# A change to a kernel

A Trainium2 kernel in Tile for eight cores. Each change is traced through the code before it is run; then its result is given, and at the end why.

## The inputs

From the reference program:

~~~python
kernel_name = 'mk_seq_postln_d1_jaxref_r8_eb6085'
_drawn_inputs = setup_float32
def setup_float32(seed: int=0):
    np.random.seed(seed)
    _w = jnp.asarray
    def _L0_attn_setup():
        import jax, jax.numpy as jnp
        import numpy as np
        MAX_DIST = 8
        GUIDANCE_WEIGHT = 0.4
        EPS_MAG = 1e-06
        EPS_COS = 1e-08
        EPS_WSUM = 1e-08
        key = jax.random.key(0)
        k1, k2 = jax.random.split(key)
        embeddings = jax.random.normal(k1, (4, 256, 128), dtype=jnp.float32)
        guidance_trajectories = jax.random.normal(k2, (64, 128), dtype=jnp.float32)
        return {'embeddings': embeddings, 'guidance_trajectories': guidance_trajectories}
    _L0_attn_in = _L0_attn_setup()
    def _L0_ffn_setup():
        import jax, jax.numpy as jnp
        import numpy as np
        B, S, D, F, E = (4, 256, 128, 512, 8)
        LN_EPS = 1e-05
        key = jax.random.key(0)
        ks = jax.random.split(key, 6)
        sc = 0.02
        return {'x': jax.random.normal(ks[0], (B, S, D), dtype=jnp.float32), 'Wr': jax.random.normal(ks[1], (D, E), dtype=jnp.float32) * sc, 'br': jnp.zeros((E,), jnp.float32), 'ln_g': jnp.ones((D,), jnp.float32), 'ln_b': jnp.zeros((D,), jnp.float32), 'W1': jax.random.normal(ks[2], (E, D, F), dtype=jnp.float32) * sc, 'b1': jnp.zeros((E, F), jnp.float32), 'W2': jax.random.normal(ks[3], (E, F, D), dtype=jnp.float32) * sc, 'b2': jnp.zeros((E, D), jnp.float32)}
    _L0_ffn_in = _L0_ffn_setup()
    _d = {'L0_attn_embeddings': _L0_attn_in['embeddings'], 'L0_attn_guidance_trajectories': _L0_attn_in['guidance_trajectories'], 'L0_ffn_Wr': _L0_ffn_in['Wr'], 'L0_ffn_br': _L0_ffn_in['br'], 'L0_ffn_ln_g': _L0_ffn_in['ln_g'], 'L0_ffn_ln_b': _L0_ffn_in['ln_b'], 'L0_ffn_W1': _L0_ffn_in['W1'], 'L0_ffn_b1': _L0_ffn_in['b1'], 'L0_ffn_W2': _L0_ffn_in['W2'], 'L0_ffn_b2': _L0_ffn_in['b2']}
    _x0 = _d['L0_attn_embeddings']
    _d['L0_attn_embeddings'] = jax.random.normal(jax.random.fold_in(jax.random.key(0), 1), (16, 256, 128), dtype=_x0.dtype)
    del _x0
    return _d
def setup_float32(seed=0):
    import zlib
    import numpy as np
    out = dict(_drawn_inputs(seed))
    spreads = {'L0_ffn_br': (0.0, 0.376),
     'L0_ffn_ln_g': (1.0, 0.6),
     'L0_ffn_ln_b': (0.0, 0.8),
     'L0_ffn_b1': (0.0, 0.8),
     'L0_ffn_b2': (0.0, 0.463)}
    factors = {'L0_ffn_Wr': 2.717, 'L0_ffn_W1': 4.831, 'L0_ffn_W2': 3.854}
    for name, (base, spread) in spreads.items():
        noise = np.random.default_rng([zlib.crc32(name.encode()), seed]).standard_normal(out[name].shape)
        drawn = base * np.exp(spread * noise) if base else spread * noise
        out[name] = jnp.asarray(drawn.astype(out[name].dtype))
    for name, factor in factors.items():
        out[name] = (out[name] * factor).astype(out[name].dtype)
    return out
def setup_inputs():
    return {k: jnp.asarray(v).astype(jnp.bfloat16) for k, v in setup_float32(0).items()}
~~~

## The kernel

This version passes the check below.

~~~python
import numpy as np
import ml_dtypes
from concourse import mybir
import concourse.bass as bass
from concourse.libnrt import logical_to_physical_core_id, PhysicalAddress, get_dma_mask_from_physical
F32 = mybir.dt.float32
BF = mybir.dt.bfloat16
U32 = mybir.dt.uint32
ACT = mybir.ActivationFunctionType
ALU = mybir.AluOpType
AX = mybir.AxisListType
def input_shard_spec():
    return {"L0_attn_embeddings": (("core_a", "core_b", "hbm"), None, None)}
def _consts():
    bf = ml_dtypes.bfloat16
    eye = np.eye(128, dtype=np.float32)
    shift = np.zeros((128, 128), np.float32)
    for p in range(127):
        shift[p + 1, p] = 1.0
    at = np.zeros((256, 256), np.float32)
    rs = np.ones(256, np.float32)
    for s in range(1, 256):
        w = min(s, 8)
        rs[s] = 10.0 * (w - 1) if w > 1 else 10.0
        for k in range(w):
            at[s - w + k, s] = (w - 1) + 9 * k if w > 1 else 1.0
    a = at.reshape(128, 2, 128, 2).transpose(0, 1, 3, 2).reshape(128, 512)
    cb = np.concatenate([eye, -eye, shift, a], 1).astype(bf)
    cf = (1e-8 * rs.reshape(128, 2)).astype(np.float32)
    cf = np.concatenate([cf, np.tile(np.arange(8, dtype=np.float32), (128, 1))], 1)
    return cb, cf
def kernel(tc, ins, outs):
    nc = tc.nc
    x, g = ins["L0_attn_embeddings"], ins["L0_attn_guidance_trajectories"]
    out = outs[0]
    V, S, T, P = nc.vector, nc.scalar, nc.tensor, nc.gpsimd
    cb_np, cf_np = _consts()
    cb_d = nc.inline_tensor(cb_np, name="cb")
    cf_d = nc.inline_tensor(cf_np, name="cf")
    with (
        tc.sbuf_pool(name="k", bufs=1) as k,
        tc.sbuf_pool(name="w", bufs=2) as w,
        tc.psum_pool(name="pa", bufs=3) as pa,
        tc.psum_pool(name="ph", bufs=3) as ph,
        tc.psum_pool(name="py", bufs=2) as py,
    ):
        xt = k.tile([128, 2, 2, 128], BF, name="xt")
        nc.sync.dma_start(out=xt[:], in_=x.rearrange("b (p j) d -> p b j d", j=2))
        gsb = k.tile([64, 128], BF, name="gsb")
        nc.scalar.dma_start(out=gsb[:], in_=g[:, :])
        cb = k.tile([128, 896], BF, name="cb_sb")
        nc.scalar.dma_start(out=cb[:], in_=cb_d[:])
        cf = k.tile([128, 10], F32, name="cf_sb")
        nc.scalar.dma_start(out=cf[:], in_=cf_d[:])
        wr = k.tile([128, 8], BF, name="wr")
        nc.sync.dma_start(out=wr[:], in_=ins["L0_ffn_Wr"][:, :])
        brb = k.tile([128, 8], BF, name="brb")
        nc.scalar.dma_start(out=brb[:], in_=ins["L0_ffn_br"].rearrange("(o e) -> o e", o=1).broadcast_to([128, 8]))
        lg = k.tile([128, 2], BF, name="lg")
        nc.sync.dma_start(out=lg[:, 0:1], in_=ins["L0_ffn_ln_g"].rearrange("(p o) -> p o", o=1))
        nc.sync.dma_start(out=lg[:, 1:2], in_=ins["L0_ffn_ln_b"].rearrange("(p o) -> p o", o=1))
        b1 = k.tile([128, 8, 4], BF, name="b1")
        nc.sync.dma_start(out=b1[:], in_=ins["L0_ffn_b1"].rearrange("e (p c) -> p e c", c=4))
        b2 = k.tile([1, 8, 128], BF, name="b2")
        nc.sync.dma_start(out=b2[:], in_=ins["L0_ffn_b2"].rearrange("(o e) d -> o e d", o=1))
        w1 = k.tile([128, 8, 512], BF, name="w1")
        w2 = k.tile([128, 8, 4, 128], BF, name="w2")
        for q in range(2):
            nc.sync.dma_start(out=w1[:, 4 * q:4 * q + 4, :], in_=ins["L0_ffn_W1"][4 * q:4 * q + 4].rearrange("e d f -> d e f"))
            nc.sync.dma_start(out=w2[:, 4 * q:4 * q + 4], in_=ins["L0_ffn_W2"][4 * q:4 * q + 4].rearrange("e (p c) d -> p e c d", c=4))
        ident, nident, shift = cb[:, 0:128], cb[:, 128:256], cb[:, 256:384]
        at = cb[:, 384:896].rearrange("p (a j q) -> p a j q", a=2, j=2)
        epsr, iota8 = cf[:, 0:2], cf[:, 2:10]
        lgf = k.tile([128, 2], F32, name="lgf")
        V.tensor_copy(lgf[:], lg[:])
        b1f = k.tile([128, 8, 4], F32, name="b1f")
        V.tensor_copy(b1f[:], b1[:])
        brf = k.tile([128, 8], F32, name="brf")
        V.tensor_copy(brf[:], brb[:])
        mh = k.tile([128, 8], F32, name="mh")
        P.memset(mh[:], -0.5)
        ones = k.tile([128, 128], BF, name="ones")
        P.memset(ones[:], 1.0)
        every = k.tile([128, 2, 8, 256], BF, name="every")
        P.memset(every[:, :, 1:, :], 0.0)
        xTs = k.tile([128, 2, 2, 132], BF, name="xTs")
        P.memset(xTs[:, :, 0, 128:132], 0.0)
        junk = k.tile([128, 512], F32, name="junk")
        gss = k.tile([64, 2], F32, name="gss")
        S.activation(junk[0:64, 0:128], gsb[:], ACT.Square, accum_out=gss[:, 0:1])
        V.tensor_scalar(gss[:, 0:1], gss[:, 0:1], 1e-16, None, ALU.max)
        P.tensor_tensor(gss[:, 1:2], gss[:, 0:1], mh[0:64, 0:1], ALU.pow)
        gn = k.tile([64, 256], BF, name="gn")
        V.tensor_scalar(gn[:, 0:128], gsb[:], gss[:, 1:2], None, ALU.mult)
        ptg = pa.tile([128, 1024], BF, name="ptg", tag="A")
        T.transpose(ptg[:, 0:64], gn[:, 0:128], ident[0:64, 0:64])
        T.transpose(ptg[:, 64:128], gsb[:], ident[0:64, 0:64])
        gw = k.tile([128, 2, 72], BF, name="gw")
        gT = k.tile([128, 64], BF, name="gT")
        V.tensor_copy(gw[:, 0, 0:64], ptg[:, 0:64])
        V.tensor_copy(gw[:, 0, 64:72], wr[:])
        V.tensor_scalar(gw[:, 1, :], gw[:, 0, :], -1.0, None, ALU.mult)
        V.tensor_copy(gT[:], ptg[:, 64:128])
        psg = pa.tile([128, 512], F32, name="psg", tag="A")
        T.matmul(psg[0:64, 0:8], lhsT=gT[:], rhs=wr[:], start=True, stop=True)
        T.matmul(psg[:, 16:24], lhsT=ones[:], rhs=wr[:], start=True, stop=True)
        g4 = k.tile([64, 137], BF, name="g4")
        V.tensor_scalar(g4[:, 0:128], gsb[:], 0.4, None, ALU.mult)
        V.memset(g4[:, 128:129], 0.0)
        V.tensor_scalar(g4[:, 129:137], psg[0:64, 0:8], 0.4, None, ALU.mult)
        cw = k.tile([128, 8], F32, name="cw")
        V.tensor_scalar(cw[:], psg[:, 16:24], -1.0, None, ALU.mult)
        for h in range(2):
            pt = pa.tile([128, 1024], BF, name="pt", tag="A")
            for j in range(2):
                T.transpose(pt[:, 128 * j:128 * j + 128], xt[:, h, j, :], ident)
            V.tensor_copy(xTs[:, h, :, 0:128], pt[:, 0:256].rearrange("p (j q) -> p j q", j=2))
            pd = pa.tile([128, 512], F32, name="pd", tag="A")
            dif = pd[:, 0:256].rearrange("p (j d) -> p j d", j=2)
            for j in range(2):
                T.matmul(dif[:, j], lhsT=nident, rhs=xt[:, h, j, :], start=True, stop=False)
                T.matmul(dif[:, j], lhsT=(shift if j else ident), rhs=xt[:, h, 1 - j, :], start=False, stop=True)
            po = pa.tile([128, 512], F32, name="po", tag="A")
            dots = po[:, 0:144].rearrange("p (j c) -> p j c", j=2)
            for j in range(2):
                hi = xTs[:, h, 1, 0:128] if j == 0 else xTs[:, h, 0, 1:129]
                T.matmul(dots[:, j], lhsT=hi, rhs=gw[:, 0, :], start=True, stop=False)
                T.matmul(dots[:, j], lhsT=xTs[:, h, j, 0:128], rhs=gw[:, 1, :], start=False, stop=True)
            ss = w.tile([128, 2], F32, name="ss")
            for j in range(2):
                S.activation(junk[:, 0:128], dif[:, j], ACT.Square, accum_out=ss[:, j:j + 1])
            sc = w.tile([128, 2], F32, name="sc")
            V.tensor_scalar(sc[:], ss[:], 1e-19, None, ALU.max)
            iv = w.tile([128, 2], F32, name="iv")
            P.tensor_tensor(iv[:], sc[:], mh[:, 0:2], ALU.pow)
            mag = w.tile([128, 2], F32, name="mag")
            V.tensor_tensor(mag[:], ss[:], iv[:], ALU.mult)
            c = w.tile([128, 2], F32, name="c")
            S.activation(c[:], mag[:], ACT.Tanh, scale=2.0)
            inv = w.tile([128, 2], F32, name="inv")
            V.scalar_tensor_tensor(inv[:], ss[:], 1e-12, iv[:], ALU.is_gt, ALU.mult)
            cs = w.tile([128, 2], F32, name="cs")
            V.scalar_tensor_tensor(cs[:], c[:], 0.6, inv[:], ALU.mult, ALU.mult)
            cn = w.tile([128, 2, 137], BF, name="cn")
            for j in range(2):
                S.activation(cn[:, j, 0:128], dif[:, j], ACT.Copy, scale=cs[:, j:j + 1])
                V.tensor_scalar(cn[:, j, 129:137], dots[:, j, 64:72], cs[:, j:j + 1], None, ALU.mult)
            V.tensor_copy(cn[:, :, 128], c[:])
            nm = w.tile([128, 2], F32, name="nm")
            V.tensor_reduce(nm[:], dots[:, :, 0:64], AX.X, ALU.max, negate=True)
            i2 = w.tile([128, 2], F32, name="i2")
            V.tensor_scalar(i2[:], inv[:], 2.0, None, ALU.mult)
            bi = w.tile([128, 2], F32, name="bi")
            V.tensor_tensor(bi[:], nm[:], i2[:], ALU.mult)
            ex = w.tile([128, 2, 64], F32, name="ex")
            den = w.tile([128, 2], F32, name="den")
            for j in range(2):
                S.activation(ex[:, j], dots[:, j, 0:64], ACT.Exp, bias=bi[:, j:j + 1], scale=i2[:, j:j + 1], accum_out=den[:, j:j + 1])
            rd = w.tile([128, 2], F32, name="rd")
            V.reciprocal(rd[:], den[:])
            q = w.tile([128, 2], F32, name="q")
            V.tensor_tensor(q[:], rd[:], c[:], ALU.mult)
            Q = w.tile([128, 2, 64], BF, name="Q")
            for j in range(2):
                V.tensor_scalar(Q[:, j], ex[:, j], q[:, j:j + 1], None, ALU.mult)
            pn = pa.tile([128, 512], F32, name="pn", tag="A")
            num = pn[:, 0:274].rearrange("p (j c) -> p j c", j=2)
            xw = pn[:, 288:304].rearrange("p (j c) -> p j c", j=2)
            paq = pa.tile([128, 512], F32, name="paq", tag="A")
            for a in range(2):
                T.matmul(paq[0:64, 0:256], lhsT=Q[:, a], rhs=at[:, a].rearrange("p j q -> p (j q)"), start=(a == 0), stop=(a == 1))
            aq = w.tile([64, 2, 128], BF, name="aq")
            S.copy(aq[:], paq[0:64, 0:256].rearrange("p (j q) -> p j q", j=2))
            for j in range(2):
                T.matmul(xw[:, j], lhsT=xTs[:, h, j, 0:128], rhs=wr[:], start=True, stop=True, skip_group_check=True)
                T.matmul(num[:, j], lhsT=at[:, 0, j], rhs=cn[:, 0], start=True, stop=False, skip_group_check=True)
                T.matmul(num[:, j], lhsT=at[:, 1, j], rhs=cn[:, 1], start=False, stop=False, skip_group_check=True)
                T.matmul(num[:, j], lhsT=aq[:, j], rhs=g4[:], start=False, stop=True, skip_group_check=True)
            rw = w.tile([128, 2], F32, name="rw")
            V.tensor_tensor(rw[:], num[:, :, 128], epsr, ALU.max)
            V.reciprocal(rw[:], rw[:])
            z = w.tile([128, 2, 128], F32, name="z")
            zw = w.tile([128, 2, 8], F32, name="zw")
            st = w.tile([128, 2, 6], F32, name="st")
            mv = w.tile([128, 2, 2], F32, name="mv")
            for j in range(2):
                V.scalar_tensor_tensor(z[:, j], num[:, j, 0:128], rw[:, j:j + 1], xt[:, h, j, :], ALU.mult, ALU.add)
                V.bn_stats(st[:, j], z[:, j])
                V.bn_aggr(mv[:, j], st[:, j])
            xws = w.tile([128, 2, 8], F32, name="xws")
            V.tensor_copy(xws[:], xw)
            for j in range(2):
                V.scalar_tensor_tensor(zw[:, j], num[:, j, 129:137], rw[:, j:j + 1], xws[:, j], ALU.mult, ALU.add)
                V.scalar_tensor_tensor(zw[:, j], cw[:], mv[:, j, 0:1], zw[:, j], ALU.mult, ALU.add)
            vv = w.tile([128, 2, 2], F32, name="vv")
            V.tensor_scalar(vv[:, 0], mv[:, :, 1], 1e-5, None, ALU.add)
            V.tensor_scalar(vv[:, 1], mv[:, :, 1], 1.0 + 1e-5, 1e-10, ALU.mult, ALU.add)
            rr = w.tile([128, 2, 2], F32, name="rr")
            P.tensor_tensor(rr[:], vv[:], mh[:, 0:4].rearrange("p (a b) -> p a b", a=2), ALU.pow)
            x1 = w.tile([128, 2, 128], F32, name="x1")
            xn = w.tile([128, 2, 128], BF, name="xn")
            lo = w.tile([128, 2, 8], F32, name="lo")
            for j in range(2):
                V.tensor_scalar(xn[:, j], z[:, j], mv[:, j, 0:1], rr[:, 1, j:j + 1], ALU.subtract, ALU.mult)
                V.tensor_scalar(x1[:, j], z[:, j], mv[:, j, 0:1], rr[:, 0, j:j + 1], ALU.subtract, ALU.mult)
                V.scalar_tensor_tensor(lo[:, j], zw[:, j], rr[:, 0, j:j + 1], brf[:], ALU.mult, ALU.add)
            m8 = w.tile([128, 2, 8], F32, name="m8")
            x8 = w.tile([128, 2, 8], U32, name="x8")
            oh = w.tile([128, 2, 8], F32, name="oh")
            el = w.tile([128, 2, 8], F32, name="el")
            gd = w.tile([128, 2], F32, name="gd")
            ngm = w.tile([128, 2], F32, name="ngm")
            xi = w.tile([128, 2], F32, name="xi")
            for j in range(2):
                V.max(m8[:, j], lo[:, j])
                V.max_index(x8[:, j], m8[:, j], lo[:, j])
            V.tensor_copy(xi[:], x8[:, :, 0])
            V.tensor_scalar(ngm[:], m8[:, :, 0], -1.0, None, ALU.mult)
            for j in range(2):
                V.tensor_scalar(oh[:, j], iota8, xi[:, j:j + 1], None, ALU.is_equal)
                S.activation(el[:, j], lo[:, j], ACT.Exp, bias=ngm[:, j:j + 1], accum_out=gd[:, j:j + 1])
            gate = w.tile([128, 2], F32, name="gate")
            V.reciprocal(gate[:], gd[:])
            og = w.tile([128, 2, 8], F32, name="og")
            for j in range(2):
                V.tensor_scalar(og[:, j], oh[:, j], gate[:, j:j + 1], None, ALU.mult)
            pxn = pa.tile([128, 1024], BF, name="pxn", tag="A")
            for j in range(2):
                T.transpose(pxn[:, 128 * j:128 * j + 128], xn[:, j], ident)
            xnT = w.tile([128, 256], BF, name="xnT")
            V.tensor_scalar(xnT[:], pxn[:, 0:256], lgf[:, 0:1], lgf[:, 1:2], ALU.mult, ALU.add)
            for e in range(8):
                yp = py.tile([128, 512], F32, name="yp")
                y = yp[:, 0:256].rearrange("p (j d) -> p j d", j=2)
                hs = w.tile([128, 4, 256], BF, name="hs")
                for cc in range(2):
                    hp = ph.tile([128, 2, 256], F32, name="hp")
                    for c2 in range(2):
                        ch = 2 * cc + c2
                        T.matmul(hp[:, c2], lhsT=w1[:, e, ch::4], rhs=xnT[:], start=True, stop=True)
                        if c2 == 0:
                            S.activation(hs[:, ch], hp[:, c2], ACT.Relu, bias=b1f[:, e, ch:ch + 1])
                        else:
                            V.tensor_scalar(hs[:, ch], hp[:, c2], b1f[:, e, ch:ch + 1], 0.0, ALU.add, ALU.max)
                for j in range(2):
                    for ch in range(4):
                        T.matmul(y[:, j], lhsT=hs[:, ch, 128 * j:128 * j + 128], rhs=w2[:, e, ch, :], start=(ch == 0), stop=False, skip_group_check=True)
                    T.matmul(y[:, j], lhsT=ones[0:1, :], rhs=b2[:, e, :], start=False, stop=True, skip_group_check=True)
                for j in range(2):
                    V.scalar_tensor_tensor(x1[:, j], y[:, j], og[:, j, e:e + 1], x1[:, j], ALU.mult, ALU.add)
            st2 = w.tile([128, 2, 6], F32, name="st2")
            mv2 = w.tile([128, 2, 2], F32, name="mv2")
            for j in range(2):
                V.bn_stats(st2[:, j], x1[:, j])
                V.bn_aggr(mv2[:, j], st2[:, j])
            v3 = w.tile([128, 2], F32, name="v3")
            V.tensor_scalar(v3[:], mv2[:, :, 1], 1e-5, None, ALU.add)
            r3 = w.tile([128, 2], F32, name="r3")
            P.tensor_tensor(r3[:], v3[:], mh[:, 0:2], ALU.pow)
            for j in range(2):
                V.tensor_scalar(every[:, h, 0, 128 * j:128 * j + 128], x1[:, j], mv2[:, j, 0:1], r3[:, j:j + 1], ALU.subtract, ALU.mult)
        with tc.collective(replica_groups=[list(range(8))], shared_outs=[every[:]], sems=1) as cc:
            recv = cc.sems[0]
            for arm in tc.SwitchCoreId([mybir.EngineType.Pool], n=128):
                lgc = arm.logical
                r = lgc % 8
                tgt = logical_to_physical_core_id(lgc - r, 0, trn_type="TRN2")
                pa_ = PhysicalAddress.from_phys(tgt)
                if r:
                    mask = get_dma_mask_from_physical(arm.pa.phys, tgt)
                    for h in range(2):
                        cc.remote_dma(every[:, h, r, :], every[:, h, 0, :], remote_sem=recv, pid=pa_.pnc, routing_id=pa_.rid, dma_engine_mask=mask)
                else:
                    cc.wait_entry_barrier(synchronizes=[every[:]])
                    cc.wait_inc(recv, 2 * (16 * 3 + 8 * 4), acquire=[every[:]])
        ov = out.rearrange("(r b) (p j) d -> p b r (j d)", r=8, j=2)
        for h in range(2):
            nc.sync.dma_start(out=ov[:, h], in_=every[:, h])
~~~

## The check

Each version is built for the chip and then run in the instruction-level simulator with its race detector on. The run must end, and the outputs must be finite and agree with the reference within bounds. A version can fail by a data race, a semaphore race, a deadlock, NaN or inf, wrong values, a read of memory that it has not written, or a refusal by the build. The simulator fills memory that was never written with NaN and refuses most reads of bytes that still belong to an earlier tile. Tile gives a tile its slot at its first write; tiles of one tag take their slots in the order in which the code first writes them, while other ready work may be reordered; a deadlock over slots is found when the kernel is built.

## Change 1, to the kernel above

~~~diff
--- before.py
+++ after.py
@@ -25,10 +25,16 @@
         for k in range(w):
             at[s - w + k, s] = (w - 1) + 9 * k if w > 1 else 1.0
     a = at.reshape(128, 2, 128, 2).transpose(0, 1, 3, 2).reshape(128, 512)
-    cb = np.concatenate([eye, -eye, shift, a], 1).astype(bf)
+    e0 = np.zeros((128, 128), np.float32)
+    e0[0, 0] = 1.0
+    eye1 = eye - e0
+    cb = np.concatenate([eye, -eye, shift, eye1, e0, a], 1).astype(bf)
     cf = (1e-8 * rs.reshape(128, 2)).astype(np.float32)
-    cf = np.concatenate([cf, np.tile(np.arange(8, dtype=np.float32), (128, 1))], 1)
+    cf = np.concatenate([cf, np.arange(128, dtype=np.float32)[:, None], np.zeros((128, 1), np.float32)], 1)
     return cb, cf
+MASK_ON_EVAC = (0, 1, 2)
+ORDER = (0, 3, 4, 1, 5, 2, 6, 7)
+POOL_MASKED = (5, 6, 7)
 def kernel(tc, ins, outs):
     nc = tc.nc
     x, g = ins["L0_attn_embeddings"], ins["L0_attn_guidance_trajectories"]
@@ -40,114 +46,123 @@
     with (
         tc.sbuf_pool(name="k", bufs=1) as k,
         tc.sbuf_pool(name="w", bufs=2) as w,
-        tc.psum_pool(name="pa", bufs=3) as pa,
+        tc.sbuf_pool(name="hsp", bufs=4) as hsp,
+        tc.sbuf_pool(name="xmp", bufs=8) as xmp,
+        tc.psum_pool(name="pa", bufs=4) as pa,
         tc.psum_pool(name="ph", bufs=3) as ph,
-        tc.psum_pool(name="py", bufs=2) as py,
+        tc.psum_pool(name="py", bufs=1) as py,
     ):
         xt = k.tile([128, 2, 2, 128], BF, name="xt")
         nc.sync.dma_start(out=xt[:], in_=x.rearrange("b (p j) d -> p b j d", j=2))
         gsb = k.tile([64, 128], BF, name="gsb")
         nc.scalar.dma_start(out=gsb[:], in_=g[:, :])
-        cb = k.tile([128, 896], BF, name="cb_sb")
-        nc.scalar.dma_start(out=cb[:], in_=cb_d[:])
-        cf = k.tile([128, 10], F32, name="cf_sb")
-        nc.scalar.dma_start(out=cf[:], in_=cf_d[:])
+        cb = k.tile([128, 1152], BF, name="cb_sb")
+        nc.sync.dma_start(out=cb[:, 0:640], in_=cb_d[:, 0:640])
         wr = k.tile([128, 8], BF, name="wr")
         nc.sync.dma_start(out=wr[:], in_=ins["L0_ffn_Wr"][:, :])
-        brb = k.tile([128, 8], BF, name="brb")
-        nc.scalar.dma_start(out=brb[:], in_=ins["L0_ffn_br"].rearrange("(o e) -> o e", o=1).broadcast_to([128, 8]))
+        warm = k.tile([128, 2], F32, name="warm")
+        V.memset(warm[:], 0.0)
+        S.activation(warm[:, 1:2], warm[:, 0:1], ACT.Exp)
+        nc.sync.dma_start(out=cb[:, 640:1152], in_=cb_d[:, 640:1152])
         lg = k.tile([128, 2], BF, name="lg")
         nc.sync.dma_start(out=lg[:, 0:1], in_=ins["L0_ffn_ln_g"].rearrange("(p o) -> p o", o=1))
         nc.sync.dma_start(out=lg[:, 1:2], in_=ins["L0_ffn_ln_b"].rearrange("(p o) -> p o", o=1))
-        b1 = k.tile([128, 8, 4], BF, name="b1")
-        nc.sync.dma_start(out=b1[:], in_=ins["L0_ffn_b1"].rearrange("e (p c) -> p e c", c=4))
-        b2 = k.tile([1, 8, 128], BF, name="b2")
-        nc.sync.dma_start(out=b2[:], in_=ins["L0_ffn_b2"].rearrange("(o e) d -> o e d", o=1))
+        b1 = k.tile([1, 8, 512], BF, name="b1")
+        nc.sync.dma_start(out=b1[:], in_=ins["L0_ffn_b1"].rearrange("(o e) f -> o e f", o=1))
         w1 = k.tile([128, 8, 512], BF, name="w1")
         w2 = k.tile([128, 8, 4, 128], BF, name="w2")
         for q in range(2):
             nc.sync.dma_start(out=w1[:, 4 * q:4 * q + 4, :], in_=ins["L0_ffn_W1"][4 * q:4 * q + 4].rearrange("e d f -> d e f"))
+        cf = k.tile([128, 4], F32, name="cf_sb")
+        nc.sync.dma_start(out=cf[:], in_=cf_d[:])
+        brb = k.tile([128, 8], BF, name="brb")
+        nc.sync.dma_start(out=brb[:], in_=ins["L0_ffn_br"].rearrange("(o e) -> o e", o=1).broadcast_to([128, 8]))
+        b2 = k.tile([8, 128], BF, name="b2")
+        nc.sync.dma_start(out=b2[:], in_=ins["L0_ffn_b2"][:, :])
+        for q in range(2):
             nc.sync.dma_start(out=w2[:, 4 * q:4 * q + 4], in_=ins["L0_ffn_W2"][4 * q:4 * q + 4].rearrange("e (p c) d -> p e c d", c=4))
-        ident, nident, shift = cb[:, 0:128], cb[:, 128:256], cb[:, 256:384]
-        at = cb[:, 384:896].rearrange("p (a j q) -> p a j q", a=2, j=2)
-        epsr, iota8 = cf[:, 0:2], cf[:, 2:10]
-        lgf = k.tile([128, 2], F32, name="lgf")
-        V.tensor_copy(lgf[:], lg[:])
-        b1f = k.tile([128, 8, 4], F32, name="b1f")
-        V.tensor_copy(b1f[:], b1[:])
-        brf = k.tile([128, 8], F32, name="brf")
-        V.tensor_copy(brf[:], brb[:])
+        ident, nident, shift, eye1, e0 = (cb[:, 128 * i:128 * i + 128] for i in range(5))
+        at = cb[:, 640:1152].rearrange("p (a j q) -> p a j q", a=2, j=2)
+        epsr, iotap = cf[:, 0:2], cf[:, 2:3]
         mh = k.tile([128, 8], F32, name="mh")
         P.memset(mh[:], -0.5)
+        xTs = k.tile([128, 2, 2, 132], BF, name="xTs")
+        P.memset(xTs[:, :, 0, 128:132], 0.0)
+        xn = k.tile([128, 2, 2, 128], BF, name="xn")
+        P.memset(xn[:, :, :, 0], 1.0)
         ones = k.tile([128, 128], BF, name="ones")
         P.memset(ones[:], 1.0)
-        every = k.tile([128, 2, 8, 256], BF, name="every")
-        P.memset(every[:, :, 1:, :], 0.0)
-        xTs = k.tile([128, 2, 2, 132], BF, name="xTs")
-        P.memset(xTs[:, :, 0, 128:132], 0.0)
         junk = k.tile([128, 512], F32, name="junk")
         gss = k.tile([64, 2], F32, name="gss")
         S.activation(junk[0:64, 0:128], gsb[:], ACT.Square, accum_out=gss[:, 0:1])
         V.tensor_scalar(gss[:, 0:1], gss[:, 0:1], 1e-16, None, ALU.max)
         P.tensor_tensor(gss[:, 1:2], gss[:, 0:1], mh[0:64, 0:1], ALU.pow)
-        gn = k.tile([64, 256], BF, name="gn")
-        V.tensor_scalar(gn[:, 0:128], gsb[:], gss[:, 1:2], None, ALU.mult)
-        ptg = pa.tile([128, 1024], BF, name="ptg", tag="A")
-        T.transpose(ptg[:, 0:64], gn[:, 0:128], ident[0:64, 0:64])
-        T.transpose(ptg[:, 64:128], gsb[:], ident[0:64, 0:64])
+        every = k.tile([128, 2, 8, 256], BF, name="every")
+        gn = k.tile([64, 128], BF, name="gn")
         gw = k.tile([128, 2, 72], BF, name="gw")
         gT = k.tile([128, 64], BF, name="gT")
-        V.tensor_copy(gw[:, 0, 0:64], ptg[:, 0:64])
-        V.tensor_copy(gw[:, 0, 64:72], wr[:])
-        V.tensor_scalar(gw[:, 1, :], gw[:, 0, :], -1.0, None, ALU.mult)
-        V.tensor_copy(gT[:], ptg[:, 64:128])
-        psg = pa.tile([128, 512], F32, name="psg", tag="A")
-        T.matmul(psg[0:64, 0:8], lhsT=gT[:], rhs=wr[:], start=True, stop=True)
-        T.matmul(psg[:, 16:24], lhsT=ones[:], rhs=wr[:], start=True, stop=True)
         g4 = k.tile([64, 137], BF, name="g4")
-        V.tensor_scalar(g4[:, 0:128], gsb[:], 0.4, None, ALU.mult)
-        V.memset(g4[:, 128:129], 0.0)
-        V.tensor_scalar(g4[:, 129:137], psg[0:64, 0:8], 0.4, None, ALU.mult)
         cw = k.tile([128, 8], F32, name="cw")
-        V.tensor_scalar(cw[:], psg[:, 16:24], -1.0, None, ALU.mult)
-        for h in range(2):
+        xws = k.tile([128, 2, 2, 8], F32, name="xws")
+        brf = k.tile([128, 8], F32, name="brf")
+        D = [dict() for _ in range(2)]
+        def front(h):
+            d = D[h]
+            d["pd"] = pd = pa.tile([128, 512], F32, name="pd", tag="A")
+            d["dif"] = dif = pd[:, 0:256].rearrange("p (j d) -> p j d", j=2)
+            for j in range(2):
+                T.matmul(dif[:, j], lhsT=nident, rhs=xt[:, h, j, :], start=True, stop=False, skip_group_check=True)
+                T.matmul(dif[:, j], lhsT=(shift if j else ident), rhs=xt[:, h, 1 - j, :], start=False, stop=True, skip_group_check=True)
+            ss = w.tile([128, 2], F32, name="ss")
+            S.activation(junk[:, 0:128], dif[:, 0], ACT.Square, accum_out=ss[:, 0:1])
+            S.activation(junk[:, 128:256], dif[:, 1], ACT.Square, accum_out=ss[:, 1:2])
+            sc = w.tile([128, 2], F32, name="sc")
+            V.tensor_scalar(sc[:], ss[:], 1e-19, None, ALU.max)
+            d["iv"] = iv = w.tile([128, 2], F32, name="iv")
+            P.tensor_tensor(iv[:], sc[:], mh[:, 0:2], ALU.pow)
+            d["ss"] = ss
             pt = pa.tile([128, 1024], BF, name="pt", tag="A")
             for j in range(2):
                 T.transpose(pt[:, 128 * j:128 * j + 128], xt[:, h, j, :], ident)
             V.tensor_copy(xTs[:, h, :, 0:128], pt[:, 0:256].rearrange("p (j q) -> p j q", j=2))
-            pd = pa.tile([128, 512], F32, name="pd", tag="A")
-            dif = pd[:, 0:256].rearrange("p (j d) -> p j d", j=2)
-            for j in range(2):
-                T.matmul(dif[:, j], lhsT=nident, rhs=xt[:, h, j, :], start=True, stop=False)
-                T.matmul(dif[:, j], lhsT=(shift if j else ident), rhs=xt[:, h, 1 - j, :], start=False, stop=True)
-            po = pa.tile([128, 512], F32, name="po", tag="A")
-            dots = po[:, 0:144].rearrange("p (j c) -> p j c", j=2)
+        def gprep():
+            V.tensor_scalar(gn[:], gsb[:], gss[:, 1:2], None, ALU.mult)
+            ptg = pa.tile([128, 1024], BF, name="ptg", tag="A")
+            T.transpose(ptg[:, 0:64], gn[:], ident[0:64, 0:64])
+            T.transpose(ptg[:, 64:128], gsb[:], ident[0:64, 0:64])
+            V.tensor_copy(gw[:, 0, 0:64], ptg[:, 0:64])
+            V.tensor_copy(gw[:, 0, 64:72], wr[:])
+            V.tensor_scalar(gw[:, 1, :], gw[:, 0, :], -1.0, None, ALU.mult)
+            S.copy(gT[:], ptg[:, 64:128])
+        def gprep2():
+            psg = pa.tile([128, 512], F32, name="psg", tag="A")
+            T.matmul(psg[0:64, 0:8], lhsT=gT[:], rhs=wr[:], start=True, stop=True, skip_group_check=True)
+            T.matmul(psg[:, 16:24], lhsT=ones[:], rhs=wr[:], start=True, stop=True, skip_group_check=True)
+            for b in range(2):
+                for j in range(2):
+                    T.matmul(psg[:, 32 + 16 * b + 8 * j:40 + 16 * b + 8 * j], lhsT=xTs[:, b, j, 0:128], rhs=wr[:], start=True, stop=True, skip_group_check=True)
+            P.tensor_scalar(g4[:, 0:128], gsb[:], 0.4, None, ALU.mult)
+            P.memset(g4[:, 128:129], 0.0)
+            V.tensor_scalar(g4[:, 129:137], psg[0:64, 0:8], 0.4, None, ALU.mult)
+            V.tensor_scalar(cw[:], psg[:, 16:24], -1.0, None, ALU.mult)
+            S.copy(xws[:].rearrange("p b j e -> p (b j e)"), psg[:, 32:64])
+            P.tensor_copy(brf[:], brb[:])
+        def attn(h):
+            d = D[h]
+            dif, pd, ss, iv = d["dif"], d["pd"], d["ss"], d["iv"]
+            dots = pd[:, 256:400].rearrange("p (j c) -> p j c", j=2)
             for j in range(2):
                 hi = xTs[:, h, 1, 0:128] if j == 0 else xTs[:, h, 0, 1:129]
-                T.matmul(dots[:, j], lhsT=hi, rhs=gw[:, 0, :], start=True, stop=False)
-                T.matmul(dots[:, j], lhsT=xTs[:, h, j, 0:128], rhs=gw[:, 1, :], start=False, stop=True)
-            ss = w.tile([128, 2], F32, name="ss")
-            for j in range(2):
-                S.activation(junk[:, 0:128], dif[:, j], ACT.Square, accum_out=ss[:, j:j + 1])
-            sc = w.tile([128, 2], F32, name="sc")
-            V.tensor_scalar(sc[:], ss[:], 1e-19, None, ALU.max)
-            iv = w.tile([128, 2], F32, name="iv")
-            P.tensor_tensor(iv[:], sc[:], mh[:, 0:2], ALU.pow)
+                T.matmul(dots[:, j], lhsT=hi, rhs=gw[:, 0, :], start=True, stop=False, skip_group_check=True)
+                T.matmul(dots[:, j], lhsT=xTs[:, h, j, 0:128], rhs=gw[:, 1, :], start=False, stop=True, skip_group_check=True)
+            nm = w.tile([128, 2], F32, name="nm")
+            V.tensor_reduce(nm[:], dots[:, :, 0:64], AX.X, ALU.max, negate=True)
             mag = w.tile([128, 2], F32, name="mag")
             V.tensor_tensor(mag[:], ss[:], iv[:], ALU.mult)
+            inv = w.tile([128, 2], F32, name="inv")
+            V.scalar_tensor_tensor(inv[:], ss[:], 1e-12, iv[:], ALU.is_gt, ALU.mult)
             c = w.tile([128, 2], F32, name="c")
             S.activation(c[:], mag[:], ACT.Tanh, scale=2.0)
-            inv = w.tile([128, 2], F32, name="inv")
-            V.scalar_tensor_tensor(inv[:], ss[:], 1e-12, iv[:], ALU.is_gt, ALU.mult)
-            cs = w.tile([128, 2], F32, name="cs")
-            V.scalar_tensor_tensor(cs[:], c[:], 0.6, inv[:], ALU.mult, ALU.mult)
-            cn = w.tile([128, 2, 137], BF, name="cn")
-            for j in range(2):
-                S.activation(cn[:, j, 0:128], dif[:, j], ACT.Copy, scale=cs[:, j:j + 1])
-                V.tensor_scalar(cn[:, j, 129:137], dots[:, j, 64:72], cs[:, j:j + 1], None, ALU.mult)
-            V.tensor_copy(cn[:, :, 128], c[:])
-            nm = w.tile([128, 2], F32, name="nm")
-            V.tensor_reduce(nm[:], dots[:, :, 0:64], AX.X, ALU.max, negate=True)
             i2 = w.tile([128, 2], F32, name="i2")
             V.tensor_scalar(i2[:], inv[:], 2.0, None, ALU.mult)
             bi = w.tile([128, 2], F32, name="bi")
@@ -156,6 +171,9 @@
             den = w.tile([128, 2], F32, name="den")
             for j in range(2):
                 S.activation(ex[:, j], dots[:, j, 0:64], ACT.Exp, bias=bi[:, j:j + 1], scale=i2[:, j:j + 1], accum_out=den[:, j:j + 1])
+            cs = w.tile([128, 2], F32, name="cs")
+            V.scalar_tensor_tensor(cs[:], c[:], 0.6, inv[:], ALU.mult, ALU.mult)
+            cn = w.tile([128, 2, 137], BF, name="cn")
             rd = w.tile([128, 2], F32, name="rd")
             V.reciprocal(rd[:], den[:])
             q = w.tile([128, 2], F32, name="q")
@@ -163,18 +181,22 @@
             Q = w.tile([128, 2, 64], BF, name="Q")
             for j in range(2):
                 V.tensor_scalar(Q[:, j], ex[:, j], q[:, j:j + 1], None, ALU.mult)
+            V.tensor_scalar(cn[:, 0, 0:128], dif[:, 0], cs[:, 0:1], None, ALU.mult)
+            S.activation(cn[:, 1, 0:128], dif[:, 1], ACT.Copy, scale=cs[:, 1:2])
+            for j in range(2):
+                V.tensor_scalar(cn[:, j, 129:137], dots[:, j, 64:72], cs[:, j:j + 1], None, ALU.mult)
+            P.tensor_copy(cn[:, :, 128], c[:])
             pn = pa.tile([128, 512], F32, name="pn", tag="A")
             num = pn[:, 0:274].rearrange("p (j c) -> p j c", j=2)
-            xw = pn[:, 288:304].rearrange("p (j c) -> p j c", j=2)
             paq = pa.tile([128, 512], F32, name="paq", tag="A")
             for a in range(2):
                 T.matmul(paq[0:64, 0:256], lhsT=Q[:, a], rhs=at[:, a].rearrange("p j q -> p (j q)"), start=(a == 0), stop=(a == 1))
             aq = w.tile([64, 2, 128], BF, name="aq")
             S.copy(aq[:], paq[0:64, 0:256].rearrange("p (j q) -> p j q", j=2))
             for j in range(2):
-                T.matmul(xw[:, j], lhsT=xTs[:, h, j, 0:128], rhs=wr[:], start=True, stop=True, skip_group_check=True)
                 T.matmul(num[:, j], lhsT=at[:, 0, j], rhs=cn[:, 0], start=True, stop=False, skip_group_check=True)
                 T.matmul(num[:, j], lhsT=at[:, 1, j], rhs=cn[:, 1], start=False, stop=False, skip_group_check=True)
+            for j in range(2):
                 T.matmul(num[:, j], lhsT=aq[:, j], rhs=g4[:], start=False, stop=True, skip_group_check=True)
             rw = w.tile([128, 2], F32, name="rw")
             V.tensor_tensor(rw[:], num[:, :, 128], epsr, ALU.max)
@@ -185,94 +207,149 @@
             mv = w.tile([128, 2, 2], F32, name="mv")
             for j in range(2):
                 V.scalar_tensor_tensor(z[:, j], num[:, j, 0:128], rw[:, j:j + 1], xt[:, h, j, :], ALU.mult, ALU.add)
+            for j in range(2):
                 V.bn_stats(st[:, j], z[:, j])
+            for j in range(2):
                 V.bn_aggr(mv[:, j], st[:, j])
-            xws = w.tile([128, 2, 8], F32, name="xws")
-            V.tensor_copy(xws[:], xw)
-            for j in range(2):
-                V.scalar_tensor_tensor(zw[:, j], num[:, j, 129:137], rw[:, j:j + 1], xws[:, j], ALU.mult, ALU.add)
-                V.scalar_tensor_tensor(zw[:, j], cw[:], mv[:, j, 0:1], zw[:, j], ALU.mult, ALU.add)
             vv = w.tile([128, 2, 2], F32, name="vv")
             V.tensor_scalar(vv[:, 0], mv[:, :, 1], 1e-5, None, ALU.add)
             V.tensor_scalar(vv[:, 1], mv[:, :, 1], 1.0 + 1e-5, 1e-10, ALU.mult, ALU.add)
             rr = w.tile([128, 2, 2], F32, name="rr")
             P.tensor_tensor(rr[:], vv[:], mh[:, 0:4].rearrange("p (a b) -> p a b", a=2), ALU.pow)
-            x1 = w.tile([128, 2, 128], F32, name="x1")
-            xn = w.tile([128, 2, 128], BF, name="xn")
+            for j in range(2):
+                V.scalar_tensor_tensor(zw[:, j], num[:, j, 129:137], rw[:, j:j + 1], xws[:, h, j], ALU.mult, ALU.add)
+                V.scalar_tensor_tensor(zw[:, j], cw[:], mv[:, j, 0:1], zw[:, j], ALU.mult, ALU.add)
             lo = w.tile([128, 2, 8], F32, name="lo")
             for j in range(2):
-                V.tensor_scalar(xn[:, j], z[:, j], mv[:, j, 0:1], rr[:, 1, j:j + 1], ALU.subtract, ALU.mult)
-                V.tensor_scalar(x1[:, j], z[:, j], mv[:, j, 0:1], rr[:, 0, j:j + 1], ALU.subtract, ALU.mult)
                 V.scalar_tensor_tensor(lo[:, j], zw[:, j], rr[:, 0, j:j + 1], brf[:], ALU.mult, ALU.add)
             m8 = w.tile([128, 2, 8], F32, name="m8")
             x8 = w.tile([128, 2, 8], U32, name="x8")
-            oh = w.tile([128, 2, 8], F32, name="oh")
+            for j in range(2):
+                V.max(m8[:, j], lo[:, j])
+            for j in range(2):
+                V.max_index(x8[:, j], m8[:, j], lo[:, j])
+            xi = w.tile([128, 2], BF, name="xi")
+            V.tensor_copy(xi[:], x8[:, :, 0])
+            nb = w.tile([128, 2], F32, name="nb")
+            V.scalar_tensor_tensor(nb[:], mv[:, :, 0], -1.0, rr[:, 1], ALU.mult, ALU.mult)
+            for j in range(2):
+                S.activation(xn[:, h, j, 1:128], z[:, j, 1:128], ACT.Identity, scale=rr[:, 1, j:j + 1], bias=nb[:, j:j + 1])
+            pxn = pa.tile([128, 1024], BF, name="pxn", tag="A")
+            for j in range(2):
+                T.transpose(pxn[:, 128 * j:128 * j + 128], xn[:, h, j], ident)
+            d["xnT"] = xnT = w.tile([128, 256], BF, name="xnT")
+            S.copy(xnT[:], pxn[:, 0:256])
+            pmi = pa.tile([128, 512], F32, name="pmi", tag="A")
+            for j in range(2):
+                T.matmul(pmi[:, 128 * j:128 * j + 128], lhsT=xi[:, j:j + 1].broadcast_to([128, 128]), rhs=ident, start=True, stop=True, skip_group_check=True)
+            d["mis"] = mis = w.tile([128, 256], BF, name="mis")
+            S.copy(mis[:], pmi[:, 0:256])
+            d["ohT"] = ohT = w.tile([8, 256], BF, name="ohT")
+            V.tensor_scalar(ohT[:], mis[0:8, :], iotap[0:8], None, ALU.is_equal)
+            d["x1"] = x1 = w.tile([128, 2, 128], F32, name="x1")
+            for j in range(2):
+                P.tensor_scalar(x1[:, j], z[:, j], mv[:, j, 0:1], rr[:, 0, j:j + 1], ALU.subtract, ALU.mult)
+            ngm = w.tile([128, 2], F32, name="ngm")
+            P.tensor_scalar(ngm[:], m8[:, :, 0], -1.0, None, ALU.mult)
             el = w.tile([128, 2, 8], F32, name="el")
             gd = w.tile([128, 2], F32, name="gd")
-            ngm = w.tile([128, 2], F32, name="ngm")
-            xi = w.tile([128, 2], F32, name="xi")
-            for j in range(2):
-                V.max(m8[:, j], lo[:, j])
-                V.max_index(x8[:, j], m8[:, j], lo[:, j])
-            V.tensor_copy(xi[:], x8[:, :, 0])
-            V.tensor_scalar(ngm[:], m8[:, :, 0], -1.0, None, ALU.mult)
-            for j in range(2):
-                V.tensor_scalar(oh[:, j], iota8, xi[:, j:j + 1], None, ALU.is_equal)
+            for j in range(2):
                 S.activation(el[:, j], lo[:, j], ACT.Exp, bias=ngm[:, j:j + 1], accum_out=gd[:, j:j + 1])
-            gate = w.tile([128, 2], F32, name="gate")
+            d["gate"] = gate = w.tile([128, 2], F32, name="gate")
             V.reciprocal(gate[:], gd[:])
-            og = w.tile([128, 2, 8], F32, name="og")
-            for j in range(2):
-                V.tensor_scalar(og[:, j], oh[:, j], gate[:, j:j + 1], None, ALU.mult)
-            pxn = pa.tile([128, 1024], BF, name="pxn", tag="A")
-            for j in range(2):
-                T.transpose(pxn[:, 128 * j:128 * j + 128], xn[:, j], ident)
-            xnT = w.tile([128, 256], BF, name="xnT")
-            V.tensor_scalar(xnT[:], pxn[:, 0:256], lgf[:, 0:1], lgf[:, 1:2], ALU.mult, ALU.add)
-            for e in range(8):
-                yp = py.tile([128, 512], F32, name="yp")
-                y = yp[:, 0:256].rearrange("p (j d) -> p j d", j=2)
-                hs = w.tile([128, 4, 256], BF, name="hs")
-                for cc in range(2):
-                    hp = ph.tile([128, 2, 256], F32, name="hp")
+        mm = k.tile([128, 128], BF, name="mm")
+        wp = k.tile([128, 8, 512], BF, name="wp")
+        def wprep():
+            lgf = k.tile([128, 2], F32, name="lgf")
+            P.tensor_copy(lgf[:], lg[:])
+            P.tensor_scalar(mm[:], eye1, lgf[:, 0:1], None, ALU.mult)
+            P.tensor_scalar(mm[0:1, :], ones[0:1, :], lgf[0:1, 0:1], -1.0, ALU.mult, ALU.mult)
+            P.tensor_copy(mm[:, 0:1], lg[:, 1:2])
+            for i, e in enumerate(ORDER):
+                pw = ph.tile([128, 512], F32, name="pw", tag="H")
+                T.matmul(pw[:], lhsT=mm[:], rhs=w1[:, e, :], start=True, stop=False)
+                T.matmul(pw[:], lhsT=e0[0:1, :], rhs=b1[:, e, :], start=False, stop=True)
+                if i % 2:
+                    S.copy(wp[:, e, :], pw[:])
+                else:
+                    V.tensor_copy(wp[:, e, :], pw[:])
+        yb = py.tile([128, 4, 128], F32, name="yb")
+        def ffn(h):
+            d = D[h]
+            xnT, mis, ohT = d["xnT"], d["mis"], d["ohT"]
+            y = yb[:, 2 * h:2 * h + 2]
+            for j in range(2):
+                T.matmul(y[:, j], lhsT=ohT[:, 128 * j:128 * j + 128], rhs=b2[:], start=True, stop=False, skip_group_check=True)
+            msk = {}
+            for e in ORDER:
+                m = xmp.tile([128, 256], BF, name="m")
+                msk[e] = m
+                if e in MASK_ON_EVAC:
+                    V.tensor_scalar(m[:], mis[:], float(e), None, ALU.is_equal)
+                elif e in POOL_MASKED:
+                    P.tensor_scalar(m[:], mis[:], float(e), None, ALU.is_equal)
+                    P.tensor_tensor(m[:], m[:], xnT[:], ALU.mult)
+                else:
+                    V.scalar_tensor_tensor(m[:], mis[:], float(e), xnT[:], ALU.is_equal, ALU.mult)
+            for e in ORDER:
+                m = msk[e]
+                ev = e in MASK_ON_EVAC
+                src = xnT if ev else m
+                hs = hsp.tile([128, 4, 256], BF, name="hs")
+                for u in range(2):
+                    hp = ph.tile([128, 2, 256], F32, name="hp", tag="H")
                     for c2 in range(2):
-                        ch = 2 * cc + c2
-                        T.matmul(hp[:, c2], lhsT=w1[:, e, ch::4], rhs=xnT[:], start=True, stop=True)
-                        if c2 == 0:
-                            S.activation(hs[:, ch], hp[:, c2], ACT.Relu, bias=b1f[:, e, ch:ch + 1])
-                        else:
-                            V.tensor_scalar(hs[:, ch], hp[:, c2], b1f[:, e, ch:ch + 1], 0.0, ALU.add, ALU.max)
+                        T.matmul(hp[:, c2], lhsT=wp[:, e, 2 * u + c2::4], rhs=src[:], start=True, stop=True, skip_group_check=True)
+                    if ev:
+                        V.scalar_tensor_tensor(hs[:, 2 * u:2 * u + 2], hp[:], 0.0, m[:].rearrange("p (o t) -> p o t", o=1).broadcast_to([128, 2, 256]), ALU.max, ALU.mult)
+                    else:
+                        S.activation(hs[:, 2 * u:2 * u + 2], hp[:], ACT.Relu)
+                last = e == ORDER[-1]
                 for j in range(2):
                     for ch in range(4):
-                        T.matmul(y[:, j], lhsT=hs[:, ch, 128 * j:128 * j + 128], rhs=w2[:, e, ch, :], start=(ch == 0), stop=False, skip_group_check=True)
-                    T.matmul(y[:, j], lhsT=ones[0:1, :], rhs=b2[:, e, :], start=False, stop=True, skip_group_check=True)
-                for j in range(2):
-                    V.scalar_tensor_tensor(x1[:, j], y[:, j], og[:, j, e:e + 1], x1[:, j], ALU.mult, ALU.add)
+                        T.matmul(y[:, j], lhsT=hs[:, ch, 128 * j:128 * j + 128], rhs=w2[:, e, ch, :], start=False, stop=(last and ch == 3), skip_group_check=True)
+            x2 = w.tile([128, 2, 128], F32, name="x2")
             st2 = w.tile([128, 2, 6], F32, name="st2")
             mv2 = w.tile([128, 2, 2], F32, name="mv2")
             for j in range(2):
-                V.bn_stats(st2[:, j], x1[:, j])
+                V.scalar_tensor_tensor(x2[:, j], y[:, j], d["gate"][:, j:j + 1], d["x1"][:, j], ALU.mult, ALU.add)
+            for j in range(2):
+                V.bn_stats(st2[:, j], x2[:, j])
+            for j in range(2):
                 V.bn_aggr(mv2[:, j], st2[:, j])
             v3 = w.tile([128, 2], F32, name="v3")
             V.tensor_scalar(v3[:], mv2[:, :, 1], 1e-5, None, ALU.add)
             r3 = w.tile([128, 2], F32, name="r3")
             P.tensor_tensor(r3[:], v3[:], mh[:, 0:2], ALU.pow)
-            for j in range(2):
-                V.tensor_scalar(every[:, h, 0, 128 * j:128 * j + 128], x1[:, j], mv2[:, j, 0:1], r3[:, j:j + 1], ALU.subtract, ALU.mult)
-        with tc.collective(replica_groups=[list(range(8))], shared_outs=[every[:]], sems=1) as cc:
-            recv = cc.sems[0]
-            for arm in tc.SwitchCoreId([mybir.EngineType.Pool], n=128):
-                lgc = arm.logical
-                r = lgc % 8
-                tgt = logical_to_physical_core_id(lgc - r, 0, trn_type="TRN2")
-                pa_ = PhysicalAddress.from_phys(tgt)
-                if r:
-                    mask = get_dma_mask_from_physical(arm.pa.phys, tgt)
-                    for h in range(2):
+            nb3 = w.tile([128, 2], F32, name="nb3")
+            V.scalar_tensor_tensor(nb3[:], mv2[:, :, 0], -1.0, r3[:], ALU.mult, ALU.mult)
+            V.tensor_scalar(every[:, h, 0, 0:128], x2[:, 0], mv2[:, 0, 0:1], r3[:, 0:1], ALU.subtract, ALU.mult)
+            S.activation(every[:, h, 0, 128:256], x2[:, 1], ACT.Identity, scale=r3[:, 1:2], bias=nb3[:, 1:2])
+        ov = out.rearrange("(r b) (p j) d -> p b r (j d)", r=8, j=2)
+        def send(h):
+            with tc.collective(replica_groups=[list(range(8))], shared_outs=[every[:, h]], sems=1) as cc:
+                recv = cc.sems[0]
+                for arm in tc.SwitchCoreId([mybir.EngineType.Pool], n=128):
+                    lgc = arm.logical
+                    r = lgc % 8
+                    tgt = logical_to_physical_core_id(lgc - r, 0, trn_type="TRN2")
+                    pa_ = PhysicalAddress.from_phys(tgt)
+                    if r:
+                        mask = get_dma_mask_from_physical(arm.pa.phys, tgt)
                         cc.remote_dma(every[:, h, r, :], every[:, h, 0, :], remote_sem=recv, pid=pa_.pnc, routing_id=pa_.rid, dma_engine_mask=mask)
-                else:
-                    cc.wait_entry_barrier(synchronizes=[every[:]])
-                    cc.wait_inc(recv, 2 * (16 * 3 + 8 * 4), acquire=[every[:]])
-        ov = out.rearrange("(r b) (p j) d -> p b r (j d)", r=8, j=2)
-        for h in range(2):
+                    else:
+                        cc.wait_entry_barrier(synchronizes=[every[:, h]])
+                        cc.wait_inc(recv, 16 * 3 + 8 * 4, acquire=[every[:, h]])
             nc.sync.dma_start(out=ov[:, h], in_=every[:, h])
+        front(0)
+        gprep()
+        front(1)
+        gprep2()
+        attn(0)
+        P.memset(every[:, :, 1:, :], 0.0)
+        wprep()
+        attn(1)
+        ffn(0)
+        ffn(1)
+        send(0)
+        send(1)
~~~

### Trace

1. Hunks in order.
 - `_consts`: `cb` grows to 1152 columns (ident, -ident, shift, eye1, e0, a). `cf` becomes [128,4]: eps in columns 0:2, the partition index in 2, zero in 3.
 - Pools: `hsp` bufs 4, `xmp` bufs 8, `pa` 3 to 4, `py` 2 to 1.
 - Loads: reordered; b1 becomes [1,8,512], b2 becomes [8,128].
 - `front`, `gprep`, `gprep2`, `attn`: the old loop body split; dots move into the `pd` bank; xw moves to `psg`; the `num` matmuls are regrouped.
 - Routing: `mis` and `ohT` replace `oh` and `og`.
 - `wprep`: folds LayerNorm weights and b1 into `wp`, through tag H.
 - `ffn`: one bank `yb` holds y for both h, with masked tokens and b2 through `ohT`.
 - `send`: one collective per h.

2. PSUM space. `pa` 4 banks, `ph` with its single tag H 3 banks, `py` 1 bank: 8 banks of 2 KiB. `yb` is 4*128*4 = 2048 bytes, exactly one bank; `pw` and `hp` are 2048 bytes each. It fits. SBUF growth is a few tens of KiB per partition against about 208 KiB usable, so no sum is needed.

3. Slots of tag A, in first-write order: pd0, pt0, ptg, pd1, pt1, psg, paq0, pn0, pxn0, pmi0, paq1, pn1, pxn1, pmi1. pd0 is held until `cn` of h=0 is made, pd1 until that of h=1. pt1 takes pt0's slot after the xTs copy; psg takes ptg's after the gw and gT copies. paq0 takes pt1's and pn0 takes psg's, since their readers come earlier. pxn0 and pmi0 follow paq0, pd0 or pn0. With pd1 held, three slots still turn over. No cycle appears. For `xmp`, ffn(0) makes 8 masks in 8 slots; ffn(1)'s first waits for the release of one of ffn(0)'s, whose readers depend on nothing in ffn(1). `w` tiles carried in `D` (ss, iv, xnT, mis, ohT, x1, gate) are written once per h and have two slots.

4. Folded weights. `mm` starts as diag(g) with entry 0 removed; row 0 becomes -g0; column 0 becomes ln_b. For m>0, `lhsT=mm` gives g_m*w1[m] - g0*w1[0]; row 0 gives ln_b.w1, and `e0[0:1, :]` adds b1. `xn` column 0 is 1 by memset, and the normalised row sums to about zero, so the missing feature 0 is minus the sum of the others. The algebra holds. Each `pw` bank has one group: one start, then one accumulation.

5. Routing. `pmi` is the sum over k of xi[k]*I[k,n] = xi[n] on all partitions; `mis[0:8]` compared with `iotap[0:8]` gives a one-hot [8,256]. A class index up to 7 is exact in BF. Experts 0, 1 and 2 mask hp after ReLU; the others mask xnT including its 1-row, which masks the bias too. The Pool operands are all SBUF (`gsb`, `mis`, `xnT`, `z`, `c`), so its lack of PSUM access is respected.

6. `front` and dots. In `pd`, dif[0] runs start then stop, then dif[1] does the same. Later dots[0] with `start=True` clears written-bits over the bank; does that hurt dif? Only bits are cleared; dif's data remain and no further matmul accumulates there. dots[0] finishes both its matmuls before dots[1] starts. These groups close. In `psg` every matmul is a single-shot group, so overlapping clears do no harm; columns 0:8, 16:24 and 32:64 are all written before they are read.

7. `num` in `pn`, with the groups regrouped:
 `T.matmul(num[:, j], lhsT=at[:, 0, j], rhs=cn[:, 0], start=True, stop=False, ...)` and `at[:, 1, j]` with start=False run for j=0, then for j=1; only then a second `for j` runs `lhsT=aq[:, j], rhs=g4[:], start=False, stop=True`.
 Do two groups stay open in one bank? num[0] is columns 0:137 and num[1] is 137:274, all within the 2 KiB bank and on all four quadrants. The Trainium skill's PSUM page says that a first matmul clears the written-bits of the whole bank on the quadrants it writes, and that a later non-first matmul overwrites where the bit is clear.
 By hand: j=0 start sets bits 0:137 and data A0; the second adds A1. j=1 start clears all bits, then sets 137:274; the second accumulates. Now aq for j=0 finds bits 0:137 clear, so it overwrites A0+A1 with aq@g4. aq for j=1 finds its bits set and adds correctly. The old code had aq inside the same j iteration, before the next start.

8. Could the scheduler save it by placing aq[0] before num[1]'s start? num[0] and num[1] need the same `cn` tiles, and num[1] comes earlier in the code than aq[0]; aq[0] must follow num[0] by its write dependency. Once num[0] can run, num[1] can run as well, with higher priority. The code order is the expected one, and no printed line forces the other.

9. Effect for even tokens (j=0). g4 column 128 is zero (`P.memset(g4[:, 128:129], 0.0)`), so num[:, 0, 128] becomes 0. `V.tensor_tensor(rw[:], num[:, :, 128], epsr, ALU.max)` yields epsr, between 1e-8 and 7e-7, and its reciprocal is about 1e6 to 1e8. z[:,0] becomes the guidance part times that factor, swamping xt. Is it finite? Magnitudes near 1e7, variance near 1e14, and its -0.5 power are all within fp32; LayerNorm rescales z to unit size. Nothing turns into inf or NaN, and the direction of half of the tokens is wrong.

10. `yb` has the same pattern. `T.matmul(y[:, j], lhsT=ohT..., rhs=b2[:], start=True, stop=False)` runs for j=0 then j=1. The second start clears the bits of columns 0:128, so the first expert matmul (e=0, ch=0, start=False) overwrites y[:,0] and the b2 term is lost for even tokens. b2 has spread 0.463, scaled by the gate. Experts after the first accumulate properly. For h=1, the j=0 start clears all of `yb`; if it were issued before ffn(0) ended, more would be lost. This second fault survives even if step 8 were otherwise.

11. Send. Each of 7 senders does one DMA per h; the wait is 16*3+8*4 = 80, half of the old 160. The semaphore is per collective. `every[:, :, 1:, :]` is cleared on Pool before `send`, and the barrier synchronises `every[:, h]`. The out DMA reads after the acquire. No unordered pair shows in the printed lines.

12. Weighing. Slots, space, engines and semaphores close. Two accumulation faults are met in code order, first `num` in attn(0), then `y`. The PSUM page says that such a clear raises no error and leaves only wrong numbers; `skip_group_check=True` stands on these matmuls. The values stay finite. The forecast is wrong values.

Verdict before the run: it gives wrong values (chance of passing: 6 in 100).

### Result

The version failed with a semaphore race.

~~~text
concourse.bass_interp.WorkerRaceCondition: Worker process crashed during simulation: 1 (exit code 1), 3 (exit code 1), 4 (exit code 1), 5 (exit code 1), 6 (exit code 1), 7 (exit code 1), 8 (exit code 1)
Worker 1 raised bass_rust.SemaphoreRace: core 6 (I-970) increments semaphore 255:monotonic_255 from 16 to 18 and is ordered neither after Pool (I-829)'s wait for it >= 16 nor after core 0 (I-822) (incremented it to 2), core 5 (I-822) (incremented it to 4), core 3 (I-822) (incremented it to 6), core 6 (I-822) (incremented it to 8), core 7 (I-822) (incremented it to 10), core 2 (I-822) (incremented it to 12), core 4 (I-822) (incremented it to 14), core 1 (I-822) (incremented it to 16), which that wait counted: on hardware it may land first and be what that wait saw instead.
(The other workers' errors are in this exception's `raised`, and on stderr.)
~~~

## Trying a fix

Seven workers crashed; only Worker 1's text is printed. Its Pool I-829 waits for semaphore 255 >= 16. The eight cores' I-822 add 2 each, making 16. Core 6's I-970 then adds 2, giving 18, and is ordered after neither that wait nor the increments counted. Likely these are the entry signals of `send(0)` and `send(1)`: the change opened `tc.collective` once per `h`. Core 6 waits for nothing from the waiting core that is sent after its wait for 16, so the second signal may replace a missing first one. A blocking `wait_inc` would hold only its own core's signals. The repair must signal entry once: one collective, both halves sent, one receive semaphore per half. Steps 7 and 10 found lost bits in `num` and `y`; zeroed banks without any `start=True` mend both, whatever the matmul order.

~~~diff
--- before.py
+++ after.py
@@ -194,6 +194,7 @@
             aq = w.tile([64, 2, 128], BF, name="aq")
             S.copy(aq[:], paq[0:64, 0:256].rearrange("p (j q) -> p j q", j=2))
-            for j in range(2):
-                T.matmul(num[:, j], lhsT=at[:, 0, j], rhs=cn[:, 0], start=True, stop=False, skip_group_check=True)
+            V.memset(pn[:, 0:274], 0.0)
+            for j in range(2):
+                T.matmul(num[:, j], lhsT=at[:, 0, j], rhs=cn[:, 0], start=False, stop=False, skip_group_check=True)
                 T.matmul(num[:, j], lhsT=at[:, 1, j], rhs=cn[:, 1], start=False, stop=False, skip_group_check=True)
             for j in range(2):
@@ -275,4 +276,5 @@
                     V.tensor_copy(wp[:, e, :], pw[:])
         yb = py.tile([128, 4, 128], F32, name="yb")
+        V.memset(yb[:], 0.0)
         def ffn(h):
             d = D[h]
@@ -280,5 +282,5 @@
             y = yb[:, 2 * h:2 * h + 2]
             for j in range(2):
-                T.matmul(y[:, j], lhsT=ohT[:, 128 * j:128 * j + 128], rhs=b2[:], start=True, stop=False, skip_group_check=True)
+                T.matmul(y[:, j], lhsT=ohT[:, 128 * j:128 * j + 128], rhs=b2[:], start=False, stop=False, skip_group_check=True)
             msk = {}
             for e in ORDER:
@@ -327,7 +329,6 @@
             S.activation(every[:, h, 0, 128:256], x2[:, 1], ACT.Identity, scale=r3[:, 1:2], bias=nb3[:, 1:2])
         ov = out.rearrange("(r b) (p j) d -> p b r (j d)", r=8, j=2)
-        def send(h):
-            with tc.collective(replica_groups=[list(range(8))], shared_outs=[every[:, h]], sems=1) as cc:
-                recv = cc.sems[0]
+        def send():
+            with tc.collective(replica_groups=[list(range(8))], shared_outs=[every[:]], sems=2) as cc:
                 for arm in tc.SwitchCoreId([mybir.EngineType.Pool], n=128):
                     lgc = arm.logical
@@ -337,9 +338,12 @@
                     if r:
                         mask = get_dma_mask_from_physical(arm.pa.phys, tgt)
-                        cc.remote_dma(every[:, h, r, :], every[:, h, 0, :], remote_sem=recv, pid=pa_.pnc, routing_id=pa_.rid, dma_engine_mask=mask)
+                        for h in range(2):
+                            cc.remote_dma(every[:, h, r, :], every[:, h, 0, :], remote_sem=cc.sems[h], pid=pa_.pnc, routing_id=pa_.rid, dma_engine_mask=mask)
                     else:
-                        cc.wait_entry_barrier(synchronizes=[every[:, h]])
-                        cc.wait_inc(recv, 16 * 3 + 8 * 4, acquire=[every[:, h]])
-            nc.sync.dma_start(out=ov[:, h], in_=every[:, h])
+                        cc.wait_entry_barrier(synchronizes=[every[:]])
+                        for h in range(2):
+                            cc.wait_inc(cc.sems[h], 16 * 3 + 8 * 4, acquire=[every[:, h]])
+            for h in range(2):
+                nc.sync.dma_start(out=ov[:, h], in_=every[:, h])
         front(0)
         gprep()
@@ -352,4 +356,3 @@
         ffn(0)
         ffn(1)
-        send(0)
-        send(1)
+        send()
~~~

One collective leaves no second entry signal to race with the wait for 16. Each receive semaphore gets one transfer per sender, so 80 per half holds. A matmul without start onto zeros gives the same sum whether a bit is set or clear, and nothing clears bits midway. No bank is added. The remaining risks are the two-semaphore form, and an error in the folded weights or masks that the race hid. A pass is likely. Chance of passing: 80 in 100.

The patched version passed the check.

The pass shows that the patched version meets no race and gives values within bounds in the simulator; it was not run on a chip. One collective gives one entry round, which cures the fault. "The repair must signal entry once" is too strict: two rounds are safe as well if the second round's signals are ordered after the first round's wait or after the increments that it counted. What the patch gives up is the separate exchange per half: neither half's transfers have an entry round of their own. The `memset` hunks were not tested alone.

## Why change 1 failed

The deciding rule is settled from the tools' source: an increment that a wait for at least a count did not count is safe if it is ordered after that wait, or after the increments that the wait counted. Core 6's entry signal of the second collective met neither condition, and core 0's `cc.wait_inc` holds back no other core's signal.

The kernel before the change sent both halves inside one collective, so there was only one round to count.

The detector says that on hardware the later signal may land first and be what the first wait saw, but no printed line shows damaged data. Harm on a chip is neither shown nor excluded.

The trace in hindsight. Step 11 went wrong: "The semaphore is per collective" is true of `recv = cc.sems[0]`, but it was carried over to the entry barrier, whose semaphore is not in the printed `cc.sems`. The step counted the 80 correctly and then closed with "No unordered pair shows". Asking which semaphore the second barrier counts on, and what holds back its signals, would have raised the race. Step 12's "semaphores close" repeats the error.

Steps 7, 9 and 10 found faults of their own: by the PSUM page, `start=True` for j=1 clears the written-bits of j=0 while that group is open. The run stopped on the race before any output was compared, so the wrong values that the verdict forecast were never seen; the patched version has neither fault. Step 8's "with higher priority" rests on no printed line.

To carry over. When one collective is split into two in sequence, check which semaphore each entry barrier counts on and what orders the second round's signals after the first round's wait, or after the increments that it counted; a receive semaphore per collective does not answer that.
